# A change to a kernel

A Trainium2 kernel in raw Bass. Each change is traced through the code before it is run; then its result is given, and at the end why.

## The inputs

The reference program's inputs, by name, type and shape:

~~~text
x: float32 [32, 128, 256]
ctx_1024: float32 [32, 128, 256]
g_xattn: float32 [1]
g_ffn: float32 [1]
L0_xattn_Wi: float32 [256, 256]
L0_xattn_bi: float32 [256]
L0_xattn_Wg: float32 [256, 256]
L0_xattn_bg: float32 [256]
L0_xattn_A: float32 [256, 256]
L0_xattn_Bm: float32 [256, 256]
L0_xattn_Wo: float32 [256, 256]
L0_xattn_bo: float32 [256]
L0_xattn_decay: float32 [1, 16, 1]
L0_ffn_w_shared_in: float32 [256, 512]
L0_ffn_w_shared_out: float32 [256, 256]
L0_ffn_w1_shared: float32 [256, 512]
L0_ffn_w2: float32 [8, 256, 256]
L0_ffn_w_gate: float32 [256, 8]
L0_ffn_gate_bias: float32 [8]
~~~

## The kernel

This version passes the check below. Parts that the changes do not touch are left out, as marked.

~~~python
from contextlib import ExitStack
import concourse.bass as bass
from concourse import mybir
F32 = mybir.dt.float32
F32R = mybir.dt.float32r
F16 = mybir.dt.float16
U32 = mybir.dt.uint32
I32 = mybir.dt.int32
ALU = mybir.AluOpType
ACT = mybir.ActivationFunctionType
AX_X = mybir.AxisListType.X
P = 128
B, S, D = 32, 128, 256
KC = D // P
BLOCKS = P // 32
HEADS = 16
E = 8
STEPS = 8
HALVES = 2
J = STEPS // HALVES
TOK = STEPS * B
TILES = S // STEPS
EPS = 1e-5
WARMUP = 6
PSCALE = 256.0
XSCALE = 1024.0
HEADROOM = 32768.0
TINY = 1e-30
WO, SO, SH, W1, WGATE, W2 = range(6)
POW2 = 0x7F800000
ROUND = 8388608.0
CHUNKS = ((0, 4), (4, 4), (8, 4))
DENSE = 12
IDS = 8
def chunk_of(t):
    return next(q for q, (first, n) in enumerate(CHUNKS) if first <= t < first + n)
def last_of(q):
    return CHUNKS[q][0] + CHUNKS[q][1] - 1
def blocks_of(q):
    return 4 * CHUNKS[q][1] + E - 1
def words_of(q):
    return -(-blocks_of(q) // IDS)
def duos_of(q):
    return (blocks_of(q) + 1) // 2
def duos_before(q):
    return sum(duos_of(n) for n in range(q))
MOST_BLOCKS = max(blocks_of(q) for q in range(len(CHUNKS)))
MOST_WORDS = -(-MOST_BLOCKS // IDS)
RING = 4
PIECES = [0, 8, 16, MOST_BLOCKS]
IN_RING = [[sum(1 for n in range(duos_before(q + 1)) if n % RING == r) for r in range(RING)] for q in range(len(CHUNKS))]
def gated_layer(nc, x, ctx_in, g_xattn, g_ffn, Wi, bi, Wg, bg, A, Bm, Wo, bo, decay,
                w_shared_in, w_shared_out, w1_shared, w2, w_gate, gate_bias, out):
    with ExitStack() as stack:
        def sb(name, shape, dt=F32):
            return stack.enter_context(nc.sbuf_tensor(name, shape, dt))
        def two(name, shape, dt=F32):
            return [sb(f"{name}{n}", shape, dt) for n in range(2)]
        def one(name, shape, dt=F32):
            return [sb(name, shape, dt)] * 2
        def sem(name):
            return stack.enter_context(nc.semaphore(name))
# ... lines 63 to 136 left out
        hs_s = (sb("hs_hi", [P, KC, TOK], F16), sb("hs_lo", [P, KC, TOK], F16))
        hid_s = [(sb(f"hid_hi{n}", [P, KC, TOK], F16), sb(f"hid_lo{n}", [P, KC, TOK], F16)) for n in range(2)]
        hid_rows = [sb(f"hid_rows{n}", [P, HALVES, 2, D], F16) for n in range(6)]
        acc = [raw_sq[n] for n in ("Wi", "Wg", "Bm", "A")] + [WgT, BmT, raw_sq["Wo"], raw_sq["so"]] + raw_w2
        hid_t = [raw_wide[n][:, k, :].bitcast(F16).rearrange("p (k r) -> p k r", k=2 * KC) for n in ("sh", "w1") for k in range(KC)]
        y_sb = [squares[n][:, k, :] for n in ("sh", "w1") for k in range(KC)]
        yg = [sb(f"yg{n}", [P, HALVES, 2, D]) for n in range(4)]
        zeros = sb("zeros", [P, 2 * D], F16)
        ones16 = sb("ones16", [P, P], F16)
        upper = sb("upper", [P, P], F16)
        ones8 = sb("ones8", [P, E])
        block_at = sb("block_at", [1, MOST_WORDS * IDS])
        hots = [sb(f"hots{q}", [P, 2 * n, 2, E], F16) for q, (_, n) in enumerate(CHUNKS)]
# ... lines 150 to 154 left out
        near, rounded, needed, upto, before = (sb(n, [P, E]) for n in ("near", "rounded", "needed", "upto", "before"))
# ... lines 156 to 160 left out
        mix = sb("mix", [P, TILES, HALVES, 2])
        hrows = [nc.dram_tensor(f"hrows{n}", [MOST_BLOCKS * P, 2 * D], F16).ap() for n in range(2)]
        yrows = [nc.dram_tensor(f"yrows{n}", [MOST_BLOCKS * P, D], F32).ap() for n in range(2)]
# ... lines 164 to 193 left out
        rec = [stack.enter_context(nc.psum_tensor(f"rec{n}", [P, KC, TOK], F32)) for n in range(2)]
        bank = [stack.enter_context(nc.psum_tensor(f"bank{n}", [P, 512], F32)) for n in range(6)]
# ... lines 196 to 216 left out
        gt_ready, inp_ready, cn_ready = sem("gt_ready"), sem("inp_ready"), sem("cn_ready")
# ... lines 218 to 236 left out
        zeroed = [sem("zeroed0"), sem("zeroed1")]
        prefix_done, routing, routed = sem("prefix_done"), sem("routing"), sem("routed")
        scattered = sem("scattered")
        ht_in = [sem(f"ht_in{r}") for r in range(RING)]
        duo_done, y_ready = sem("duo_done"), sem("y_ready")
        y_out = [sem(f"y_out{r}") for r in range(RING)]
        gathered = [sem(f"gathered{r}") for r in range(4)]
        first_added, combined, mix_ready = sem("first_added"), sem("combined"), sem("mix_ready")
        top_ready, ld_ready, lt_ready = sem("top_ready"), sem("ld_ready"), sem("lt_ready")
        numden, rden_ready, ex_ready, esum_ready, rsum_ready, rsg_ready = (
            sem(n) for n in ("numden_ready", "rden_ready", "ex_ready", "esum_ready", "rsum_ready", "rsg_ready"))
        top_at_ready, chosen_ready, hot_ready, hot_w_ready, picked_ready, wts_ready = (
            sem(n) for n in ("top_at_ready", "chosen_ready", "hot_ready", "hot_w_ready", "picked_ready", "wts_ready"))
# ... lines 250 to 252 left out
        pair_used = [sem(f"pair_used{k}") for k in range(E)]
        BIASES = 16 * 2
        SMALL = 16 * 4
        B_WO, B_SO, B_INP, B_GATE, B_T2, B_LG, B_COUNT = 4, 0, 2, 3, 0, 3, 1
        B_SHA, B_SHB, B_W1A, B_W1B = 0, 1, 0, 1
        B_TX = [1, 1] + [2] * (TILES - 2)
        B_PAIR = [4, 1, 2, 5, 4, 5, 5, 1]
        def flat(t3):
            return t3.rearrange("p a b -> p (a b)")
        def halves(ap):
            return ap.rearrange("p (s b j) -> p s b j", s=HALVES, b=B)
        def by_time(ap):
            return ap.rearrange("p b (j s) -> p s b j", s=HALVES)
        def step_of(t3, t):
            return t3[:, :, :].rearrange("p c (s b j) -> p c s b j", s=HALVES, b=B)[:, :, t % HALVES, :, t // HALVES]
        class Static:
            static = True
            def n(self, m):
                return m + 1
            def steps(self, m, t):
                return STEPS * m + t
            def dma(self, m):
                return 16 * (m // 2 + 1)
            def dense(self, m):
                return DENSE <= m < TILES
            def nth(self, m):
                return m - DENSE + 1
            def pairs(self, m, n):
                return E * (m - DENSE) + n + 1
            def context(self, m):
                return 16 * BLOCKS * (m // 2 + 1)
            def has(self, m):
                return 0 <= m < TILES
            def tile(self, m):
                return m
        LAST = TILES + 3
        def run(eng, iteration):
            for i in range(1, LAST):
                iteration(i, first)
        AT = ([(i, slot) for i in (8, 9, 10, 12) for slot in (0, 2, 3, 5)] + [(13, slot) for slot in (0, 1, 2, 3, 5)]
              + [(14, slot) for slot in (0, 1, 2)] + [(16, slot) for slot in range(6) for _ in range(2)])
        DUOS = {}
        for n, at in enumerate(AT):
            DUOS.setdefault(at, []).append(n)
        START = [AT[duos_before(q)][0] for q in range(len(CHUNKS))]
        COMBINE = {12: (0,), 13: (1, 2), 14: (3,), 16: (4, 5), 17: (6, 7), 18: (8, 9, 10, 11)}
        def duo_bank(n, i, slot):
            if i < TILES:
                return bank[{0: 5, 1: 3, 2: 5, 3: 4, 5: 5}[slot]][:, :]
            return flat(rec[n % 2][:, :, :])
        def duo_chunk(n):
            q = next(q for q in range(len(CHUNKS)) if n < duos_before(q + 1))
            j = n - duos_before(q)
            return q, j, min(2, blocks_of(q) - 2 * j)
        def evacuated(i, slot):
            return max(n for at, ns in DUOS.items() if at <= (i, slot) for n in ns) + 1
        first = Static()
        block = stack.enter_context(nc.Block())
        @block.sync
        def _(sp):
            def part(t2):
                return t2[:, :].rearrange("(b j) e -> b j e", j=J)
            def load_x(m, k):
                sp.dma_start(x_sb[m % 2][:, :], x_tiles[k.tile(m)]).then_inc(x_in[m % 2], 16)
            def load_xr(i, k):
                sp.dma_start(xr_sb[i % 2][:, :], x_tiles[k.tile(i)]).then_inc(xr_in[i % 2], 16)
            def load_c(m, k):
                for i in range(BLOCKS):
                    sp.dma_start(c_sb[m % 2][32 * i:32 * (i + 1), :, :], c_tiles[k.tile(m), i]).then_inc(c_in[m % 2], 16)
            def square(n, w):
                sp.dma_start(raw_sq[n][:, :, :], w.rearrange("(k p) i -> p k i", p=P)).then_inc(load[n], 16)
# ... lines 324 to 352 left out
            def turn_rows(n):
                q, j, blocks = duo_chunk(n)
                if j == 0:
                    sp.wait_ge(scattered, 16 * 4 * (last_of(q) + 1))
                if n < RING:
                    sp.wait_ge(wide_lo, 3)
                else:
                    sp.wait_ge(duo_done, n - RING + 1)
                sp.dma_start_transpose(hid_t[n % RING][:, :, 0:blocks * P],
                                       hrows[q % 2][2 * P * j:2 * P * j + blocks * P, :]).then_inc(ht_in[n % RING], 16)
            def store_y(n):
                q, j, blocks = duo_chunk(n)
                if q >= 2 and j == 0:
                    for r in range(4):
                        sp.wait_ge(gathered[r], 64 * sum(1 for t in range(last_of(q - 2) + 1) if t % 4 == r))
                sp.wait_ge(y_ready, n + 1)
                sp.dma_start(yrows[q % 2][2 * P * j:2 * P * j + blocks * P, :].rearrange("(b p) d -> p b d", p=P),
                             y_sb[n % RING].rearrange("p (b d) -> p b d", d=D)[:, 0:blocks, :]).then_inc(y_out[n % RING], 16)
            def cleared(n, piece):
                if n == 0 and piece == 0:
                    sp.wait_ge(zeros_ready, 1)
                at = slice(PIECES[piece], PIECES[piece + 1])
                sp.dma_start(hrows[n].rearrange("(b p) d -> p b d", p=P)[:, at, :],
                             zeros[:, :].unsqueeze(1).to_broadcast([P, at.stop - at.start, 2 * D])).then_inc(zeroed[n], 16)
            def store_out(t):
                sp.wait_ge(combined, t + 1)
                sp.dma_start(o_tiles[t], acc[t][:, :, :].rearrange("p s d -> p (s d)")).then_inc(out_done[t % 2], 16)
            def iteration(i, k):
                m = i + 3
                if k.has(m):
                    sp.wait_ge(xn1_ready, k.n(m - 2))
                    load_x(m, k)
                m = i + 3
                if k.has(m):
                    sp.wait_ge(turned, k.n(m - 2))
                    load_c(m, k)
                if k.has(i):
                    if k.has(i - 2):
                        sp.wait_ge(x1_ready, k.n(i - 2))
                    load_xr(i, k)
                if i <= 6:
                    cleared((i - 1) // 3, (i - 1) % 3)
                for t in COMBINE.get(i - 1, ()):
                    store_out(t)
                for slot in range(STEPS):
                    for n in DUOS.get((i, slot), ()):
                        store_y(n)
                        if n + RING < duos_before(duo_chunk(n)[0] + 1):
                            turn_rows(n + RING)
                for q in range(len(CHUNKS)):
                    if i == START[q] - 1:
                        for n in range(RING):
                            turn_rows(duos_before(q) + n)
                if k.dense(i - 3):
                    sp.wait_ge(pair_used[E - 1], k.nth(i - 3))
                    sp.dma_start(o_tiles[i - 3], acc[i - 3][:, :, :].rearrange("p s d -> p (s d)")).then_inc(out_done[(i - 3) % 2], 16)
            run(sp, iteration)
            for t in COMBINE[LAST - 1]:
                store_out(t)
            for n in range(2):
                sp.wait_ge(out_done[n], 16 * (TILES // 2))
        @block.tensor
        def _(pe):
            def transposed(dst, src):
                for kr in range(KC):
                    for kc in range(KC):
                        last = pe.transpose(dst[:, kc * D + kr * P:kc * D + (kr + 1) * P],
                                            src[:, kr, kc * P:(kc + 1) * P], ident[:, :])
                return last
            def composed(dst, right):
                for kc in range(KC):
                    for mk in range(KC):
                        last = pe.matmul(dst[:, kc * D:(kc + 1) * D], raw_sq["Wi"][:, mk, kc * P:(kc + 1) * P],
                                         right[:, mk, :], start=(kc == 0 and mk == 0), stop=(mk == KC - 1),
                                         skip_group_check=True)
                return last
            def feature_product(dst, n, acts, start, col=0, done=None):
                w_hi, w_lo = split[n]
                a_hi, a_lo = acts
# ... lines 432 to 441 left out
            def token_product(dst, w, acts, s, start):
                a_hi, a_lo = acts
                first = start
                for kc in range(KC):
                    for a, part in ((a_hi, 0), (a_hi, 1), (a_lo, 0)):
                        last = pe.matmul(dst, a[:, kc, s * P:(s + 1) * P], w(part, kc), start=first,
                                         stop=(kc == KC - 1 and a is a_lo), skip_group_check=True)
                        first = False
                return last
# ... lines 451 to 466 left out
            def pair(n, m):
                q, s = n // 2, n % 2
                last = token_product(bank[B_PAIR[n]][:, :],
                                     lambda part, kc: split["w2"][part][:, kc, 2 * q:2 * q + 2, :].rearrange("p e c -> p (e c)"),
                                     hid_s[m % 2], s, True)
                last.then_inc(pair_done[n], 1)
# ... lines 473 to 532 left out
            def inp_product(a, k):
                if not k.has(a):
                    return
                if a == 1:
                    pe.wait_ge(inp_ready, k.n(0))
                pe.wait_ge(ret_hi, k.n(a))
                pe.wait_ge(ret_lo, k.n(a))
                feature_product(bank[B_INP], "inp", ret_s[a % 2], True).then_inc(inp_done, 1)
            def gate_product(a, k):
                if not k.has(a):
                    return
                if k.has(a - 1):
                    pe.wait_ge(gt_ready, k.n(a - 1))
                if k.has(a - 3):
                    pe.wait_ge(lg_ready, k.n(a - 3))
                if (a - 1, 1) in DUOS:
                    pe.wait_ge(y_ready, evacuated(a - 1, 1))
                feature_product(bank[B_GATE], "gate", ret_s[a % 2], True).then_inc(gate_done, 1)
            def addend_bm(a, k):
                if not k.has(a):
                    return
                pe.wait_ge(bias_in, k.n(a))
                rec_flat = flat(rec[a % 2][:, :, :])
                feature_product(rec_flat, "bm", ret_s[a % 2], False).then_inc(bm_done, 1)
            def addend_a(a, k):
                if not k.has(a):
                    return
                pe.wait_ge(cn_ready, k.n(a))
                for oc in range(KC):
                    for kc in range(KC):
                        last = pe.matmul(rec[a % 2][:, oc, :], whole_a[:, kc, oc * P:(oc + 1) * P], cn[a % 2][:, kc, :],
                                         start=False, stop=(kc == KC - 1), skip_group_check=True)
                last.then_inc(ac_done, 1)
# ... lines 566 to 630 left out
            def w1_part(d, col, dst, done, k):
                if k.dense(d):
                    feature_product(dst, "w1", xn2_s[d % 2], True, col=col).then_inc(done, 1)
                    return
                for s in range(HALVES):
                    last = token_product(dst[:, s * D:(s + 1) * D], lambda part, kc: split["w1"][part][:, kc, col:col + D],
                                         xn2_s[d % 2], s, s == 0)
                last.then_inc(done, 1)
            def duos_at(i, slot):
                for n in DUOS.get((i, slot), ()):
                    if n == 0:
                        pe.wait_ge(w2_lo, E)
                    if i >= TILES:
                        pe.wait_ge(st_ready, STEPS * TILES)
                        if AT[n - 2][0] >= TILES:
                            pe.wait_ge(y_ready, n - 1)
                    elif slot == 0:
                        if (i - 1, 5) in DUOS:
                            pe.wait_ge(y_ready, evacuated(i - 1, 5))
                    elif slot == 1:
                        pe.wait_ge(lg_ready, i - 1)
                    elif slot == 2:
                        pe.wait_ge(y_ready, evacuated(i, 0))
                    elif slot == 3:
                        pe.wait_ge(x1_ready, i)
                    else:
                        pe.wait_ge(y_ready, evacuated(i, 2))
                    duo(n, duo_bank(n, i, slot))
            def iteration(i, k):
# ... lines 660 to 671 left out
                if k.dense(e):
                    pe.wait_ge(pair_used[3], k.nth(e))
                    pair(5, e)
                recurrence(i, 1, k)
# ... lines 676 to 690 left out
                if k.dense(e):
                    pe.wait_ge(pair_used[5], k.nth(e))
                    pair(6, e)
                recurrence(i, 3, k)
# ... lines 695 to 705 left out
                if k.dense(e):
                    if k.has(d):
                        pe.wait_ge(hid_ready, k.n(d))
                    pe.wait_ge(pair_used[1], k.nth(e))
                    pair(7, e)
                recurrence(i, 4, k)
# ... lines 712 to 714 left out
                if k.dense(d):
                    if k.has(c):
                        pe.wait_ge(x1_ready, k.n(c))
                    if k.dense(e):
                        pe.wait_ge(pair_used[4], k.nth(e))
                    pe.wait_ge(hid_hi, k.n(d))
                    pe.wait_ge(hid_lo, k.n(d))
# ... lines 722 to 728 left out
                if k.dense(d):
                    if k.dense(e):
                        pe.wait_ge(pair_used[7], k.nth(e))
                    pair(1, d)
                    pe.wait_ge(inp_ready, min(k.n(a), TILES))
                    if k.dense(e):
                        pe.wait_ge(pair_used[2], k.nth(e))
                    pair(2, d)
                    if (i, 2) in DUOS and i < TILES:
                        pe.wait_ge(y_ready, evacuated(i, 2))
                    if k.dense(e):
                        pe.wait_ge(pair_used[6], k.nth(e))
                    pair(3, d)
                recurrence(i, 6, k)
                x_transposed(f, k)
                addend_a(a, k)
                if k.has(c):
# ... lines 746 to 750 left out
                if k.dense(d):
                    pe.wait_ge(pair_used[0], k.nth(d))
                    pair(4, d)
                recurrence(i, 7, k)
                if k.has(c):
# ... lines 756 to 762 left out
                    if k.dense(d):
                        pe.wait_ge(pair_used[1], k.nth(d))
                    feature_product(bank[B_SHB], "sh", xn2_s[c % 2], True, col=D).then_inc(sh_done, 1)
                    if c == 0:
                        pe.wait_ge(wide_lo, 2)
                    if k.has(a):
                        pe.wait_ge(gt_ready, k.n(a))
                    else:
                        pe.wait_ge(lg_ready, k.n(d))
                    for s in range(HALVES):
                        for kc in range(KC):
                            for v in xn2_s[c % 2]:
                                last = pe.matmul(bank[B_LG][:, s * 2 * E:(s + 1) * 2 * E], v[:, kc, s * P:(s + 1) * P],
                                                 wgate_s[:, kc, :], start=(s == 0 and kc == 0 and v is xn2_s[c % 2][0]),
                                                 stop=(kc == KC - 1 and v is xn2_s[c % 2][1]), skip_group_check=True)
                    last.then_inc(lg_done, 1)
            run(pe, iteration)
        @block.scalar
        def _(act):
            def tanh_step(i, t, k):
                if k.has(i):
                    if t == 0 and k.has(i - 2):
                        act.wait_ge(wo_done, k.n(i - 2))
                    act.wait_ge(sum_done, k.steps(i, t) + 1)
                    act.activation(step_of(state[i % 2], t), step_of(rec[i % 2], t), ACT.Tanh,
                                   scale=1.0 / PSCALE).then_inc(st_ready, 1)
# ... lines 789 to 799 left out
            def bias_set(a, k):
                if not k.has(a):
                    return
                if k.static and a == 0:
                    act.wait_ge(setup_dve, 6)
                if k.static and a == 1:
                    act.wait_ge(setup_dve, 7)
                if k.has(a - 2):
                    act.wait_ge(st_ready, k.steps(a - 2, STEPS))
                act.copy(flat(rec[a % 2][:, :, :]), flat(bm_bias[:, :, :])).then_inc(bias_in, 1)
            def wo_preset(c, k):
# ... lines 811 to 817 left out
                if (c, 3) in DUOS:
                    act.wait_ge(y_ready, evacuated(c, 3))
                if k.dense(c - 2):
                    act.wait_ge(pair_used[4], k.nth(c - 2))
                act.copy(bank[B_WO][:, :].rearrange("p (s d) -> p s d", s=HALVES),
                         bo_fold[:, :].unsqueeze(1).to_broadcast([P, HALVES, D])).then_inc(wo_bias, 1)
            def ret_high(a, k):
                if not k.has(a):
                    return
                act.wait_ge(ret_ready, k.n(a))
                if k.has(a - 1):
                    act.wait_ge(bm_done, k.n(a - 1))
                act.copy(flat(ret_s[a % 2][0][:, :, :]), flat(ret[a % 2][:, :, :])).then_inc(ret_hi, 1)
            def inp_biased(a, k):
                if not k.has(a):
                    return
                act.wait_ge(inp_done, k.n(a))
                if k.has(a - 1):
                    act.wait_ge(cn_ready, k.n(a - 1))
                for kc in range(KC):
                    last = act.activation(inp[a % 2][:, kc, :], bank[B_INP][:, kc * TOK:(kc + 1) * TOK],
                                          ACT.Identity, bias=cols[:, kc:kc + 1])
                last.then_inc(inp_ready, 1)
            def gate_tanh(a, k):
                if not k.has(a):
# ... lines 843 to 870 left out
            def w2_high(e):
                act.wait_ge(load["w2"], 16 * E)
                act.wait_ge(scale_chain, 20)
                act.mul(raw_w2[e][:, :, :], raw_w2[e][:, :, :], scale[:, W2:W2 + 1]).then_inc(scaled, 1)
                act.wait_ge(scaled, e + 4)
                act.copy(split["w2"][0][:, :, e, :], raw_w2[e][:, :, :]).then_inc(ffn2_hi, 1)
# ... lines 877 to 929 left out
            tanh_step(0, 7, first)
            def y_evacuated(i, slot):
                for n in DUOS.get((i, slot), ()):
                    act.wait_ge(duo_done, n + 1)
                    if n < RING:
                        act.wait_ge(wsum_done, 3)
                    else:
                        act.wait_ge(y_out[n % RING], 16 * (n // RING))
                    cols = slice(0, duo_chunk(n)[2] * D)
                    act.copy(y_sb[n % RING][:, cols], duo_bank(n, i, slot)[:, cols]).then_inc(y_ready, 1)
            def y_evacuated_at(i, spot):
                if i < TILES:
                    slots = {2: (0, 1), 3: (2,), 5: (3,), 6: (5,)}.get(spot, ())
                else:
                    slots = (spot - 1,)
                for slot in slots:
                    y_evacuated(i, slot)
            def iteration(i, k):
                a, c, d, f = i + 1, i - 1, i - 2, i + 2
# ... lines 949 to 971 left out
                tanh_step(i, 2, k)
                y_evacuated_at(i, 2)
                bias_set(a, k)
                if i == 1:
                    act.wait_ge(scaled, 3)
                    act.copy(flat(split["w1"][0][:, :, :]), flat(raw_wide["w1"][:, :, :])).then_inc(wide_hi, 1)
                if 3 <= i <= 6:
                    w2_high(2 * (i - 3))
                tanh_step(i, 3, k)
                inp_biased(a, k)
                if k.has(d):
                    act.wait_ge(hid_ready, k.n(d))
                    if k.dense(d):
                        if k.dense(d - 2):
                            act.wait_ge(pair_done[E - 1], k.nth(d - 2))
                        act.copy(flat(hid_s[d % 2][0][:, :, :]), flat(hid[:, :, :])).then_inc(hid_hi, 1)
                    else:
# ... lines 989 to 1014 left out
                tanh_step(i, 7, k)
                if k.has(c):
                    act.wait_ge(sha_done, k.n(c))
                    if k.has(c - 1):
                        act.wait_ge(hs_ready, k.n(c - 1))
                    act.activation(flat(sil_s[:, :, :]), bank[B_SHA][:, :], ACT.Silu, scale=in_un[:, 0:1]).then_inc(sil_s_ready, 1)
                if 3 <= i <= 6:
                    w2_high(2 * (i - 3) + 1)
            run(act, iteration)
        @block.vector
        def _(dve):
            def low(n, whole, hi, signal):
                dve.tensor_tensor(n, whole, hi.bitcast(F32) if hi.dtype == F32R else hi, ALU.subtract).then_inc(signal, 1)
            def weight_max(n, w, names):
                dve.wait_ge(load[n], names)
                dve.tensor_reduce(wmax[:, w:w + 1], {"Wo": raw_sq["Wo"], "so": raw_sq["so"], "sh": raw_wide["sh"], "w1": raw_wide["w1"],
                                                     "wgate": raw_wgate}[n][:, :, :].rearrange("p k d -> p (k d)"),
                                  AX_X, ALU.max, apply_absolute_value=True).then_inc(wmax_ready, 1)
            def expert_max(e):
                dve.wait_ge(load["w2"], 16 * E)
                dve.tensor_reduce(w2max[:, e:e + 1], flat(raw_w2[e][:, :, :]), AX_X, ALU.max,
                                  apply_absolute_value=True).then_inc(wmax_ready, 1)
            def power_scales(lo, hi, n, sums):
                cols = slice(lo, hi)
                dve.tensor_scalar(wsum[:, cols], sums[:, cols], TINY, None, ALU.max).then_inc(scale_chain, 1)
                dve.wait_ge(scale_chain, n + 1)
                dve.reciprocal(wsum[:, cols], wsum[:, cols]).then_inc(scale_chain, 1)
                dve.wait_ge(scale_chain, n + 2)
                dve.tensor_scalar(scale[:, cols].bitcast(I32), wsum[:, cols].bitcast(I32), POW2, None, ALU.bitwise_and).then_inc(scale_chain, 1)
                dve.wait_ge(scale_chain, n + 3)
                dve.tensor_scalar(scale[:, cols], scale[:, cols], HEADROOM, None, ALU.mult).then_inc(scale_chain, 1)
                dve.wait_ge(scale_chain, n + 4)
                dve.reciprocal(unscale[:, cols], scale[:, cols]).then_inc(scale_chain, 1)
# ... lines 1048 to 1065 left out
            def add_pair(n, m, k):
# ... lines 1067 to 1069 left out
                o = acc[m][:, s, :]
                dve.wait_ge(pair_done[n], k.nth(m))
                dve.wait_ge(acc_ready, k.n(m))
                if n >= 2:
                    dve.wait_ge(pair_used[n - 2], k.nth(m))
                dve.scalar_tensor_tensor(out=o, in0=bank[B_PAIR[n]][:, 0:D], scalar=wts[m % 2][:, s, 2 * q:2 * q + 1],
                                         in1=o, op0=ALU.mult, op1=ALU.add).then_inc(pair_half, 1)
                dve.wait_ge(pair_half, k.pairs(m, n))
                dve.scalar_tensor_tensor(out=o, in0=bank[B_PAIR[n]][:, D:2 * D], scalar=wts[m % 2][:, s, 2 * q + 1:2 * q + 2],
                                         in1=o, op0=ALU.mult, op1=ALU.add).then_inc(pair_used[n], 1)
            def combine_first(t):
                dve.wait_ge(gathered[t % 4], 64 * (t // 4 + 1))
                dve.wait_ge(mix_ready, t + 1)
                dve.wait_ge(acc_ready, t + 1)
                for s in range(HALVES):
                    last = dve.scalar_tensor_tensor(out=acc[t][:, s, :], in0=yg[t % 4][:, s, 0, :], scalar=mix[:, t, s, 0:1],
                                                    in1=acc[t][:, s, :], op0=ALU.mult, op1=ALU.add)
                last.then_inc(first_added, 1)
            def combine_second(t):
                dve.wait_ge(first_added, t + 1)
                for s in range(HALVES):
                    last = dve.scalar_tensor_tensor(out=acc[t][:, s, :], in0=yg[t % 4][:, s, 1, :], scalar=mix[:, t, s, 1:2],
                                                    in1=acc[t][:, s, :], op0=ALU.mult, op1=ALU.add)
                last.then_inc(combined, 1)
            def places(q):
                n, base = 2 * CHUNKS[q][1], 7 * q
                pre = bank[B_COUNT]
                dve.wait_ge(prefix_done, q + 1)
                dve.tensor_scalar(near[:, :], pre[:, n * E:(n + 1) * E], 1.0 / P, (P - 1) / (2.0 * P), ALU.mult, ALU.add).then_inc(routing, 1)
                dve.wait_ge(routing, base + 1)
                dve.tensor_scalar(rounded[:, :], near[:, :], ROUND, None, ALU.add).then_inc(routing, 1)
                dve.wait_ge(routing, base + 2)
                dve.tensor_scalar(needed[:, :], rounded[:, :], -ROUND, None, ALU.add).then_inc(routing, 1)
                dve.wait_ge(routing, base + 3)
                dve.tensor_tensor_scan(upto[:, :], ones8[:, :], needed[:, :], 0.0, ALU.mult, ALU.add).then_inc(routing, 1)
                dve.wait_ge(routing, base + 4)
                dve.tensor_tensor(before[:, :], upto[:, :], needed[:, :], ALU.subtract).then_inc(routing, 1)
                blocks = words_of(q) * IDS
                dve.wait_ge(pattern, 1)
                dve.tensor_tensor(reached[:, 0:blocks, :], block_at[:, 0:blocks].unsqueeze(2).to_broadcast([1, blocks, E]),
                                  upto[0:1, :].unsqueeze(1).to_broadcast([1, blocks, E]), ALU.is_ge).then_inc(routing, 1)
                dve.wait_ge(routing, base + 5)
                dve.scalar_tensor_tensor(out=place[:, 0:n, :], in0=before[:, :].unsqueeze(1).to_broadcast([P, n, E]), scalar=float(P),
                                         in1=pre[:, 0:n * E].rearrange("p (g e) -> p g e", g=n),
                                         op0=ALU.mult, op1=ALU.add).then_inc(routing, 1)
# ... lines 1115 to 1136 left out
            def context_turned(a, k):
                if not k.has(a):
                    return
                if k.has(a - 1):
                    dve.wait_ge(c2_ready, k.n(a - 1))
                dve.wait_ge(c_in[a % 2], k.context(a))
                dve.transpose(flat(c_turned[:, :, :]), flat(c_sb[a % 2][:, :, :])).then_inc(turned, 1)
            def scanned(a, k):
                if not k.has(a):
                    return
                dve.wait_ge(c2_ready, k.n(a))
                dve.tensor_tensor_scan(r[a % 2][:, :, :, :].rearrange("p c b t -> p (c b t)"),
                                       dmask[:, :, :, :].rearrange("p c b t -> p (c b t)"),
                                       c2[a % 2][:, :, :, :].rearrange("p c b t -> p (c b t)"),
                                       0.0, ALU.mult, ALU.add).then_inc(r_ready, 1)
# ... lines 1152 to 1162 left out
            def ret_low(a, k):
                if not k.has(a):
                    return
                dve.wait_ge(ret_hi, k.n(a))
                dve.wait_ge(ret_ready, k.n(a))
                if k.has(a - 1):
                    dve.wait_ge(bm_done, k.n(a - 1))
                low(flat(ret_s[a % 2][1][:, :, :]), flat(ret[a % 2][:, :, :]), flat(ret_s[a % 2][0][:, :, :]), ret_lo)
            def blend(a, k):
                if not k.has(a):
                    return
                dve.wait_ge(inp_ready, k.n(a))
                dve.wait_ge(gt_ready, k.n(a))
                if k.has(a - 1):
                    dve.wait_ge(ac_done, k.n(a - 1))
                dve.scalar_tensor_tensor(out=flat(cn[a % 2][:, :, :]), in0=flat(gt[a % 2][:, :, :]), scalar=-1.0,
                                         in1=flat(inp[a % 2][:, :, :]), op0=ALU.add, op1=ALU.mult).then_inc(cn_ready, 1)
            def projected(c, k):
                if not k.has(c):
                    return
                dve.wait_ge(wo_done, k.n(c))
                dve.wait_ge(xr_in[c % 2], k.dma(c))
                dve.scalar_tensor_tensor(out=x1[c % 2][:, :, :].rearrange("p s d -> p (s d)"), in0=bank[B_WO][:, :],
                                         scalar=unscale[:, WO:WO + 1], in1=xr_sb[c % 2][:, :],
                                         op0=ALU.mult, op1=ALU.add).then_inc(x1_ready, 1)
            def x_stats(f, k):
                if not k.has(f):
                    return
                dve.wait_ge(x_in[f % 2], k.dma(f))
                for s in range(HALVES):
                    last = dve.bn_stats(st1[f % 2][:, s, :], x_sb[f % 2][:, s * D:(s + 1) * D])
                last.then_inc(ln1_stats, 1)
            def x_aggregate(f, k):
                if not k.has(f):
                    return
                for s in range(HALVES):
                    last = dve.bn_aggr(mv1[f % 2][:, s, :], st1[f % 2][:, s, :])
                last.then_inc(ln1_aggr, 1)
            def x_variance(f, k):
                if not k.has(f):
                    return
                dve.wait_ge(ln1_aggr, k.n(f))
                dve.tensor_scalar(ve1[f % 2][:, :], mv1[f % 2][:, :, 1], EPS, None, ALU.add)
                dve.tensor_scalar(nm1[f % 2][:, :], mv1[f % 2][:, :, 0], -1.0, None, ALU.mult).then_inc(ln1_var, 1)
            def first_moments(f):
                x_stats(f, first)
                dve.wait_ge(ln1_stats, first.n(f))
                x_aggregate(f, first)
                x_variance(f, first)
# ... lines 1212 to 1294 left out
            def expert_scales():
                dve.wait_ge(wsum_done, 4)
                power_scales(W2, W2 + 1, 16, bank[5])
                dve.wait_ge(scale_chain, 21)
                dve.tensor_tensor(out_un[:, 1:2], unhidden[:, 1:2], unscale[:, W2:W2 + 1], ALU.mult).then_inc(scale_chain, 1)
                dve.wait_ge(scale_chain, 22)
                dve.tensor_tensor(tgf_un[:, :], out_un[:, 1:2], tgf, ALU.mult).then_inc(scale_chain, 1)
                dve.wait_ge(scale_chain, 23)
            def odds(d, k):
                if not k.has(d):
                    return
                dve.wait_ge(numden, k.n(d))
                dve.reciprocal(rden[:, :, :], den[:, :, :]).then_inc(rden_ready, 1)
                dve.wait_ge(rden_ready, k.n(d))
                dve.tensor_tensor(ex[:, :, :], num[:, :, :], rden[:, :, :], ALU.mult).then_inc(ex_ready, 1)
                dve.wait_ge(ex_ready, k.n(d))
                dve.tensor_reduce(esum[:, :], ex[:, :, :], AX_X, ALU.add).then_inc(esum_ready, 1)
# ... lines 1312 to 1500 left out
        def _(pool):
# ... lines 1502 to 1506 left out
            def low(n, whole, hi, signal):
                pool.tensor_tensor(n, whole, hi, ALU.subtract).then_inc(signal, 1)
            def x_rstd(f, k):
                if not k.has(f):
                    return
                pool.wait_ge(ln1_var, k.n(f))
                pool.tensor_tensor(rs1[f % 2][:, :], ve1[f % 2][:, :], minus_half[:, :], ALU.pow).then_inc(ln1_rstd, 1)
                pool.wait_ge(ln1_rstd, k.n(f))
                pool.tensor_tensor(nr1[f % 2][:, :], nm1[f % 2][:, :], rs1[f % 2][:, :], ALU.mult).then_inc(ln1_shift, 1)
            def w2_low(e):
                pool.wait_ge(ffn2_hi, e + 2)
                low(split["w2"][1][:, :, e, :], raw_w2[e][:, :, :], split["w2"][0][:, :, e, :], w2_lo)
# ... lines 1519 to 1544 left out
            low(flat(split["w1"][1][:, :, :]), flat(raw_wide["w1"][:, :, :]), flat(split["w1"][0][:, :, :]), wide_lo)
            def scatter(t, s, pick):
                q = chunk_of(t)
                if t == CHUNKS[q][0] and s == 0 and pick == 0:
                    pool.wait_ge(zeroed[q % 2], 16 * (len(PIECES) - 1))
                    pool.wait_ge(routed, 7 * q + 5)
                    if q >= 2:
                        for r in range(RING):
                            pool.wait_ge(ht_in[r], 16 * IN_RING[q - 2][r])
                at = (2 * (t - CHUNKS[q][0]) + s) * 2 + pick
                pool.indirect_dma_start(hrows[q % 2], bass.IndirectOffsetOnAxis(ap=slots_i[q][:, at:at + 1], axis=0),
                                        hid_rows[t % 6][:, s, :, :].rearrange("p a d -> p (a d)"), None,
                                        bounds_check=blocks_of(q) * P - 1, oob_is_err=False).then_inc(scattered, 16)
            def gather(t, s, pick):
                q = chunk_of(t)
                if t == CHUNKS[q][0] and s == 0 and pick == 0:
                    for r in range(RING):
                        pool.wait_ge(y_out[r], 16 * IN_RING[q][r])
                if t >= 4 and s == 0 and pick == 0:
                    pool.wait_ge(combined, t - 3)
                at = (2 * (t - CHUNKS[q][0]) + s) * 2 + pick
                pool.indirect_dma_start(yg[t % 4][:, s, pick, :], None, yrows[q % 2],
                                        bass.IndirectOffsetOnAxis(ap=slots_i[q][:, at:at + 1], axis=0),
                                        bounds_check=blocks_of(q) * P - 1, oob_is_err=False).then_inc(gathered[t % 4], 16)
            SCATTERS, GATHERS = {}, {}
            def spread(plan, tiles, spots):
                rows = [(t, s, pick) for t in tiles for s in range(HALVES) for pick in range(2)]
                for row, at in zip(rows, spots, strict=True):
                    plan.setdefault(at, []).append(row)
            def slots(*iterations, each=1):
                return [(i, t) for i in iterations for t in range(STEPS) for _ in range(each)]
            spread(SCATTERS, range(0, 4), slots(6, 7))
            spread(SCATTERS, range(4, 8), slots(10, 11))
            spread(GATHERS, range(0, 4), slots(12, 13))
            spread(SCATTERS, range(8, 12), slots(14, 15))
            spread(GATHERS, range(4, 8), slots(16, each=2))
            spread(GATHERS, range(8, 12), slots(17, each=2))
            def moves(i, t):
                if i < TILES and ((i, t) in SCATTERS or (i, t) in GATHERS):
                    pool.wait_ge(st_ready, STEPS * i + t + 1)
                for row in SCATTERS.get((i, t), ()):
                    scatter(*row)
                for row in GATHERS.get((i, t), ()):
                    gather(*row)
            def iteration(i, k):
                c, d, f = i - 1, i - 2, i + 2
                moves(i, 0)
                moves(i, 1)
                if k.has(d) and d < TILES - 1:
                    pool.wait_ge(hs_hi, k.n(d))
                    if k.has(d - 1):
                        pool.wait_ge(so_done, k.n(d - 1))
                    low(flat(hs_s[1][:, :, :]), flat(hs[:, :, :]), flat(hs_s[0][:, :, :]), hs_lo)
                moves(i, 2)
                x_rstd(f, k)
                moves(i, 3)
                if k.has(c):
                    pool.wait_ge(ln2_var, k.n(c))
                    pool.tensor_tensor(rs2[c % 2][:, :], ve2[c % 2][:, :], minus_half[:, :], ALU.pow).then_inc(ln2_rstd, 1)
                    pool.wait_ge(ln2_rstd, k.n(c))
                    pool.tensor_tensor(nr2[c % 2][:, :], nm2[c % 2][:, :], rs2[c % 2][:, :], ALU.mult).then_inc(ln2_shift, 1)
                if k.has(d) and d < TILES - 1:
                    pool.wait_ge(hid_hi, k.n(d))
                    if k.dense(d):
                        if k.dense(d - 2):
                            pool.wait_ge(pair_done[E - 1], k.nth(d - 2))
                        low(flat(hid_s[d % 2][1][:, :, :]), flat(hid[:, :, :]), flat(hid_s[d % 2][0][:, :, :]), hid_lo)
                    else:
                        low(hid_rows[d % 6][:, :, 1, :], hid[:, :, :], hid_rows[d % 6][:, :, 0, :], hid_lo)
                moves(i, 4)
                if 3 <= i <= 6:
                    w2_low(2 * (i - 3))
                    w2_low(2 * (i - 3) + 1)
                for t in range(5, STEPS):
                    moves(i, t)
            run(pool, iteration)
_INS = ["x", "ctx_1024", "g_xattn", "g_ffn", "L0_xattn_Wi", "L0_xattn_bi", "L0_xattn_Wg", "L0_xattn_bg", "L0_xattn_A",
        "L0_xattn_Bm", "L0_xattn_Wo", "L0_xattn_bo", "L0_xattn_decay", "L0_ffn_w_shared_in", "L0_ffn_w_shared_out",
        "L0_ffn_w1_shared", "L0_ffn_w2", "L0_ffn_w_gate", "L0_ffn_gate_bias"]
_OUTS = [((B, S, D), "float32")]
def kernel(**inputs):
# ... lines 1626 to 1631 left out
    for name in _INS:
        a = _np.ascontiguousarray(inputs[name])
        arrays[f"in_{name}_dram"] = a
        args.append(nc.dram_tensor(f"in_{name}_dram", a.shape, _mybir.dt.from_np(a.dtype), kind="ExternalInput").ap())
    for i, (shape, dtype) in enumerate(_OUTS):
        dt = _mybir.dt.from_np(_np.dtype(dtype))
        args.append(nc.dram_tensor(f"out_{i}_dram", shape, dt, kind="ExternalOutput").ap())
# ... lines 1639 to 1642 left out
~~~

## The check

Each version is built for the chip and then run in the instruction-level simulator with its race detector on. The run must end, and the outputs must be finite and agree with the reference within bounds. A version can fail by a data race, a semaphore race, a deadlock, NaN or inf, wrong values, a read of memory that it has not written, or a refusal by the build. The simulator fills memory that was never written with NaN and refuses most reads of bytes that still belong to an earlier tile. The race detector takes semaphore waits and drains, with what follows from them, as order. Queue order serves between TensorE's matmuls and transposes, except in the row-tile case below; on another engine it does not order a compute instruction's write after an earlier compute instruction's read, whatever the distance. It also counts as data races, when nothing orders them, two engines on one PSUM bank and 32-partition quadrant, reads included; two matmuls from different row tiles of one tiling mode into one bank and quadrant; and two Pool instructions in which different Q7 cores both read or both write the same 16 partitions, the cores being counted from each operand's start partition. A wait on an engine's compute instruction covers its earlier compute instructions. Most reads of SBUF or PSUM bytes last written under another tensor's name are refused, padding included.

## Change 1, to the kernel above

~~~diff
--- before.py
+++ after.py
@@ -29,8 +29,9 @@
 WO, SO, SH, W1, WGATE, W2 = range(6)
 POW2 = 0x7F800000
 ROUND = 8388608.0
-CHUNKS = ((0, 4), (4, 4), (8, 4))
-DENSE = 12
+CHUNKS = ((0, 3), (3, 4), (7, 4))
+DENSE = 11
+FETCHED = 6
 IDS = 8
 def chunk_of(t):
     return next(q for q, (first, n) in enumerate(CHUNKS) if first <= t < first + n)
@@ -140,7 +141,7 @@
         acc = [raw_sq[n] for n in ("Wi", "Wg", "Bm", "A")] + [WgT, BmT, raw_sq["Wo"], raw_sq["so"]] + raw_w2
         hid_t = [raw_wide[n][:, k, :].bitcast(F16).rearrange("p (k r) -> p k r", k=2 * KC) for n in ("sh", "w1") for k in range(KC)]
         y_sb = [squares[n][:, k, :] for n in ("sh", "w1") for k in range(KC)]
-        yg = [sb(f"yg{n}", [P, HALVES, 2, D]) for n in range(4)]
+        yg = [sb(f"yg{n}", [P, HALVES, 2, D]) for n in range(FETCHED)]
         zeros = sb("zeros", [P, 2 * D], F16)
         ones16 = sb("ones16", [P, P], F16)
         upper = sb("upper", [P, P], F16)
@@ -240,7 +241,7 @@
         ht_in = [sem(f"ht_in{r}") for r in range(RING)]
         duo_done, y_ready = sem("duo_done"), sem("y_ready")
         y_out = [sem(f"y_out{r}") for r in range(RING)]
-        gathered = [sem(f"gathered{r}") for r in range(4)]
+        gathered = [sem(f"gathered{r}") for r in range(FETCHED)]
         first_added, combined, mix_ready = sem("first_added"), sem("combined"), sem("mix_ready")
         top_ready, ld_ready, lt_ready = sem("top_ready"), sem("ld_ready"), sem("lt_ready")
         numden, rden_ready, ex_ready, esum_ready, rsum_ready, rsg_ready = (
@@ -289,15 +290,18 @@
         def run(eng, iteration):
             for i in range(1, LAST):
                 iteration(i, first)
-        AT = ([(i, slot) for i in (8, 9, 10, 12) for slot in (0, 2, 3, 5)] + [(13, slot) for slot in (0, 1, 2, 3, 5)]
-              + [(14, slot) for slot in (0, 1, 2)] + [(16, slot) for slot in range(6) for _ in range(2)])
+        AT = ([(i, slot) for i in (7, 8) for slot in (0, 1, 2, 3, 5)] + [(11, slot) for slot in (2, 3, 5)]
+              + [(12, slot) for slot in (0, 1, 2, 3, 5)] + [(13, slot) for slot in (0, 1, 2)] + [(14, 1)]
+              + [(15, slot) for slot in (1, 2, 4)] + [(16, slot) for slot in range(5) for _ in range(2)][:9])
         DUOS = {}
         for n, at in enumerate(AT):
             DUOS.setdefault(at, []).append(n)
         START = [AT[duos_before(q)][0] for q in range(len(CHUNKS))]
-        COMBINE = {12: (0,), 13: (1, 2), 14: (3,), 16: (4, 5), 17: (6, 7), 18: (8, 9, 10, 11)}
+        COMBINE = {11: (0,), 12: (1, 2), 16: (3, 4), 17: (5, 6), 18: (7, 8, 9, 10)}
         def duo_bank(n, i, slot):
             if i < TILES:
+                if i == TILES - 1:
+                    return bank[{1: 3, 2: 2, 4: 3}[slot]][:, :]
                 return bank[{0: 5, 1: 3, 2: 5, 3: 4, 5: 5}[slot]][:, :]
             return flat(rec[n % 2][:, :, :])
         def duo_chunk(n):
@@ -363,8 +367,8 @@
             def store_y(n):
                 q, j, blocks = duo_chunk(n)
                 if q >= 2 and j == 0:
-                    for r in range(4):
-                        sp.wait_ge(gathered[r], 64 * sum(1 for t in range(last_of(q - 2) + 1) if t % 4 == r))
+                    for r in range(FETCHED):
+                        sp.wait_ge(gathered[r], 64 * sum(1 for t in range(last_of(q - 2) + 1) if t % FETCHED == r))
                 sp.wait_ge(y_ready, n + 1)
                 sp.dma_start(yrows[q % 2][2 * P * j:2 * P * j + blocks * P, :].rearrange("(b p) d -> p b d", p=P),
                              y_sb[n % RING].rearrange("p (b d) -> p b d", d=D)[:, 0:blocks, :]).then_inc(y_out[n % RING], 16)
@@ -649,8 +653,16 @@
                             pe.wait_ge(y_ready, evacuated(i - 1, 5))
                     elif slot == 1:
                         pe.wait_ge(lg_ready, i - 1)
+                    elif i == TILES - 1 and slot == 2:
+                        pe.wait_ge(inp_ready, TILES)
+                        pe.wait_ge(pair_used[2], first.nth(i - 3))
+                    elif i == TILES - 1 and slot == 4:
+                        pe.wait_ge(y_ready, evacuated(i, 1))
+                    elif slot == 2 and (i, 0) in DUOS:
+                        pe.wait_ge(y_ready, evacuated(i, 0))
                     elif slot == 2:
-                        pe.wait_ge(y_ready, evacuated(i, 0))
+                        if (i - 1, 5) in DUOS:
+                            pe.wait_ge(y_ready, evacuated(i - 1, 5))
                     elif slot == 3:
                         pe.wait_ge(x1_ready, i)
                     else:
@@ -733,9 +745,9 @@
                     pe.wait_ge(inp_ready, min(k.n(a), TILES))
                     if k.dense(e):
                         pe.wait_ge(pair_used[2], k.nth(e))
-                    pair(2, d)
                     if (i, 2) in DUOS and i < TILES:
                         pe.wait_ge(y_ready, evacuated(i, 2))
+                    pair(2, d)
                     if k.dense(e):
                         pe.wait_ge(pair_used[6], k.nth(e))
                     pair(3, d)
@@ -769,6 +781,7 @@
                         pe.wait_ge(gt_ready, k.n(a))
                     else:
                         pe.wait_ge(lg_ready, k.n(d))
+                        pe.wait_ge(y_ready, evacuated(TILES - 1, 4))
                     for s in range(HALVES):
                         for kc in range(KC):
                             for v in xn2_s[c % 2]:
@@ -939,7 +952,7 @@
                     act.copy(y_sb[n % RING][:, cols], duo_bank(n, i, slot)[:, cols]).then_inc(y_ready, 1)
             def y_evacuated_at(i, spot):
                 if i < TILES:
-                    slots = {2: (0, 1), 3: (2,), 5: (3,), 6: (5,)}.get(spot, ())
+                    slots = {2: (0, 1), 3: (2,), 5: (3, 4), 6: (5,)}.get(spot, ())
                 else:
                     slots = (spot - 1,)
                 for slot in slots:
@@ -975,8 +988,8 @@
                 if i == 1:
                     act.wait_ge(scaled, 3)
                     act.copy(flat(split["w1"][0][:, :, :]), flat(raw_wide["w1"][:, :, :])).then_inc(wide_hi, 1)
-                if 3 <= i <= 6:
-                    w2_high(2 * (i - 3))
+                if 2 <= i <= 5:
+                    w2_high(2 * (i - 2))
                 tanh_step(i, 3, k)
                 inp_biased(a, k)
                 if k.has(d):
@@ -1018,8 +1031,8 @@
                     if k.has(c - 1):
                         act.wait_ge(hs_ready, k.n(c - 1))
                     act.activation(flat(sil_s[:, :, :]), bank[B_SHA][:, :], ACT.Silu, scale=in_un[:, 0:1]).then_inc(sil_s_ready, 1)
-                if 3 <= i <= 6:
-                    w2_high(2 * (i - 3) + 1)
+                if 2 <= i <= 5:
+                    w2_high(2 * (i - 2) + 1)
             run(act, iteration)
         @block.vector
         def _(dve):
@@ -1078,17 +1091,17 @@
                 dve.scalar_tensor_tensor(out=o, in0=bank[B_PAIR[n]][:, D:2 * D], scalar=wts[m % 2][:, s, 2 * q + 1:2 * q + 2],
                                          in1=o, op0=ALU.mult, op1=ALU.add).then_inc(pair_used[n], 1)
             def combine_first(t):
-                dve.wait_ge(gathered[t % 4], 64 * (t // 4 + 1))
+                dve.wait_ge(gathered[t % FETCHED], 64 * (t // FETCHED + 1))
                 dve.wait_ge(mix_ready, t + 1)
                 dve.wait_ge(acc_ready, t + 1)
                 for s in range(HALVES):
-                    last = dve.scalar_tensor_tensor(out=acc[t][:, s, :], in0=yg[t % 4][:, s, 0, :], scalar=mix[:, t, s, 0:1],
+                    last = dve.scalar_tensor_tensor(out=acc[t][:, s, :], in0=yg[t % FETCHED][:, s, 0, :], scalar=mix[:, t, s, 0:1],
                                                     in1=acc[t][:, s, :], op0=ALU.mult, op1=ALU.add)
                 last.then_inc(first_added, 1)
             def combine_second(t):
                 dve.wait_ge(first_added, t + 1)
                 for s in range(HALVES):
-                    last = dve.scalar_tensor_tensor(out=acc[t][:, s, :], in0=yg[t % 4][:, s, 1, :], scalar=mix[:, t, s, 1:2],
+                    last = dve.scalar_tensor_tensor(out=acc[t][:, s, :], in0=yg[t % FETCHED][:, s, 1, :], scalar=mix[:, t, s, 1:2],
                                                     in1=acc[t][:, s, :], op0=ALU.mult, op1=ALU.add)
                 last.then_inc(combined, 1)
             def places(q):
@@ -1560,12 +1573,12 @@
                 if t == CHUNKS[q][0] and s == 0 and pick == 0:
                     for r in range(RING):
                         pool.wait_ge(y_out[r], 16 * IN_RING[q][r])
-                if t >= 4 and s == 0 and pick == 0:
-                    pool.wait_ge(combined, t - 3)
+                if t >= FETCHED and s == 0 and pick == 0:
+                    pool.wait_ge(combined, t - FETCHED + 1)
                 at = (2 * (t - CHUNKS[q][0]) + s) * 2 + pick
-                pool.indirect_dma_start(yg[t % 4][:, s, pick, :], None, yrows[q % 2],
+                pool.indirect_dma_start(yg[t % FETCHED][:, s, pick, :], None, yrows[q % 2][0:blocks_of(q) * P, :],
                                         bass.IndirectOffsetOnAxis(ap=slots_i[q][:, at:at + 1], axis=0),
-                                        bounds_check=blocks_of(q) * P - 1, oob_is_err=False).then_inc(gathered[t % 4], 16)
+                                        bounds_check=blocks_of(q) * P - 1, oob_is_err=False).then_inc(gathered[t % FETCHED], 16)
             SCATTERS, GATHERS = {}, {}
             def spread(plan, tiles, spots):
                 rows = [(t, s, pick) for t in tiles for s in range(HALVES) for pick in range(2)]
@@ -1573,18 +1586,24 @@
                     plan.setdefault(at, []).append(row)
             def slots(*iterations, each=1):
                 return [(i, t) for i in iterations for t in range(STEPS) for _ in range(each)]
-            spread(SCATTERS, range(0, 4), slots(6, 7))
-            spread(SCATTERS, range(4, 8), slots(10, 11))
-            spread(GATHERS, range(0, 4), slots(12, 13))
-            spread(SCATTERS, range(8, 12), slots(14, 15))
-            spread(GATHERS, range(4, 8), slots(16, each=2))
-            spread(GATHERS, range(8, 12), slots(17, each=2))
+            spread(SCATTERS, range(0, 3), slots(5, 6)[:12])
+            spread(SCATTERS, range(3, 7), slots(9, 10))
+            spread(GATHERS, range(0, 3), slots(11, 12)[:12])
+            spread(SCATTERS, range(7, 11), slots(13, 14))
+            spread(GATHERS, range(3, 5), slots(15))
+            spread(GATHERS, range(5, 7), slots(16))
+            spread(GATHERS, range(7, 11), slots(17, each=2))
+            def two_ago(t, s, pick):
+                n = 4 * t + 2 * s + pick - 2
+                pool.wait_ge(gathered[n // 4 % FETCHED], 64 * (n // 4 // FETCHED) + 16 * (n % 4 + 1))
             def moves(i, t):
                 if i < TILES and ((i, t) in SCATTERS or (i, t) in GATHERS):
                     pool.wait_ge(st_ready, STEPS * i + t + 1)
                 for row in SCATTERS.get((i, t), ()):
                     scatter(*row)
                 for row in GATHERS.get((i, t), ()):
+                    if i >= TILES:
+                        two_ago(*row)
                     gather(*row)
             def iteration(i, k):
                 c, d, f = i - 1, i - 2, i + 2
@@ -1612,9 +1631,9 @@
                     else:
                         low(hid_rows[d % 6][:, :, 1, :], hid[:, :, :], hid_rows[d % 6][:, :, 0, :], hid_lo)
                 moves(i, 4)
-                if 3 <= i <= 6:
-                    w2_low(2 * (i - 3))
-                    w2_low(2 * (i - 3) + 1)
+                if 2 <= i <= 5:
+                    w2_low(2 * (i - 2))
+                    w2_low(2 * (i - 2) + 1)
                 for t in range(5, STEPS):
                     moves(i, t)
             run(pool, iteration)
~~~

### Trace

**Step 1, hunks in order.**
- `CHUNKS`, `DENSE = 11`, `FETCHED = 6`: chunk edges, dense tiles, all duo and block counts.
- `yg` and `gathered`: rings of 4 become 6.
- `AT`, `COMBINE`, `duo_bank`: duo times; at i = 15 banks 3, 2, 3.
- `store_y`: its gathered waits, modulo 6.
- `duos_at`: new guards for (15,2), (15,4) and slot 2 without slot 0.
- PE: the `evacuated(i, 2)` wait moves before `pair(2, d)`; `lg` gains a wait.
- ScalarE: slot 4 is evacuated at spot 5; `w2_high` at i = 2..5.
- `combine_*`, `gather`: ring 6; `yrows` sliced to the chunk's blocks.
- `SCATTERS`, `GATHERS`: new times; `two_ago` before gathers at i >= 16.
- `w2_low` at i = 2..5.

**Step 2, counts.** `blocks_of` gives 19, 23, 23, and `duos_of` gives 10, 12, 12, so 34. `AT` has 10 + 3 + 5 + 3 + 1 + 3 + 9 = 34. `START` is [7, 11, 15]. `MOST_BLOCKS` stays 23, so `PIECES` still covers `hrows`. Chunk 0 writes only 19 blocks of `yrows[0]`, and the gather source is sliced to 19 blocks, so its operand names no unwritten rows. Scatter spots number 12, 16, 16 for 3, 4, 4 tiles. Gather spots number 12, 8, 8, 16 for 3, 2, 2, 4 tiles. All `strict=True` zips match.

**Step 3, does bank 3 conflict at i = 15?** Duo 22 at (15,1) waits `lg_ready >= 14`, the logits of tile 13 from i = 14. Duo 24 at (15,4) waits `evacuated(15, 1)` = 23. The next bank 3 writer is the `lg` product of tile 14; its else branch waits `y_ready >= evacuated(15, 4)` = 25. ScalarE evacuates slot 4 at spot 5, behind no PE work that needs slot 7. `gate_product(16)` does not exist. At (14,1), `gate_product(15)` waits `evacuated(14, 1)`. Bank 3 is ordered.

**Step 4, bank 2 at (15,2).** Its users in the printed lines are `B_INP` and pair 2. The duo waits `inp_ready >= 16` and `pair_used[2] >= nth(12)` = 2, the last earlier readers. `pair(2, 13)` now comes after the wait on `evacuated(15, 2)`. The moved line serves exactly this. At i = 13, duo (13,2) is on bank 5 and `pair(3, 11)` is after the same wait. No conflict here.

**Step 5, slot 2 at i = 11.** Neither (11,0) nor (10,5) is in `DUOS`, so no wait is made; bank 5 was last used at (8,5). Duo 10 cannot run before its transpose, issued by SP at the end of i = 10. SP's `store_y(9)` at (8,5) has waited `y_ready >= 10`, which precedes that transpose. The partly omitted `duo` must wait `ht_in`; on that footing the old read is ordered.

**Step 6, rings of y and transposed rows.** Duo 22 is evacuated into `y_sb[2]` after `y_out[2] >= 16 * 5`: stores 2, 6, 10, 14, 18. `turn_rows(22)` at i = 14 waits scattered >= 704, all 11 tiles, and `duo_done >= 19`; `turn_rows(25)` waits 22, met by (14,1). Chunk 2 scatters into `hrows[0]` wait the chunk 0 totals of `ht_in`. `store_y(22)` waits `gathered[0..2] >= 64`. Can gather 6, also on `gathered[0]`, satisfy that wait? It first needs `combined >= 1`, which itself needs `gathered[0] >= 64`. No.

**Step 7, gather buffers.** Tile 6 reuses `yg[0]` after `combined >= 1`; tile 10 reuses `yg[4]` after `combined >= 5`, tile 4, combined at i = 16. `combined` rises in order of t. `COMBINE` holds 0..10 once each, and 11..15 leave through the dense store, so `out_done` ends at 128 each. The calls in the vector iteration are left out.

**Step 8, the w2 work one iteration earlier.** `w2_high(0)` at i = 2 waits `scale_chain >= 20`. `expert_scales` supplies that count, but its call lies in omitted lines, so a cycle can be neither shown nor excluded. Duo 0 at (7,0) waits `w2_lo >= 8`, produced at i = 5.

**Step 9, space.** `yg` grows by 2 × 4096 = 8192 bytes per partition. The total cannot be formed.

**Step 10, `two_ago`.** Its line is `pool.wait_ge(gathered[n // 4 % FETCHED], 64 * (n // 4 // FETCHED) + 16 * (n % 4 + 1))`. First trip: gather (5,0,0) at (16,0) is number 20, so n = 18, tile 4, and the wait is `gathered[4] >= 48`. The increments on `gathered[4]` come from gathers 16, 17, 18, 19, each 16, issued at (15,4..7). Is gather 19 held until 18 has landed? `moves` at i = 15 waits only `st_ready`, and `two_ago` runs only for i >= TILES. All four may be in flight, so 16, 17 and 19 can make 48 while 18 is open.

**Step 11, does it heal later?** Gather 21 waits n = 19, `gathered[4] >= 64`, a full total. Gather 22 waits n = 20, `gathered[5] >= 16`; gather 21 is already issued on `gathered[5]` and can supply 16 alone. Gather 23 waits for 32 with 22 in flight. At i = 17 the same holds: gather (7,0,2nd), number 30, waits n = 28, `gathered[1] >= 64 + 16`, with 29 in flight. Three of every four waits are partial counts.

**Step 12, does the queue order them?** All are issued from Pool. The Trainium skill, in DMA: Bandwidth & Descriptors, says DMAs through one engine or queue may finish writes out of order, and that two in flight sharing one semaphore let a wait pass early; it asks for one semaphore per slot in flight. Existing waits fit that: `ht_in` and `y_out` have one per ring slot, and `gathered` was only waited at multiples of 64. The new wait does not protect data, since `combine_first` still waits the full 64; the fault is in the semaphore alone.

**Step 13, weighing.** Banks, rings and counts close. What remains is the partial wait in `two_ago`, first met at (16,0) with `gathered[4] >= 48`, which different increments can meet. It does not depend on hidden lines, except on how strictly the detector treats DMAs of one queue. Space and the placement of `expert_scales` are lesser unknowns. The forecast is a semaphore race.

Verdict before the run: it fails with a semaphore race (chance of passing: 35 in 100).

### Result

The version failed with a semaphore race.

~~~text
SemaphoreRace: Pool (I-11006) waits for semaphore $211 gathered4 >= 48, which can be met by Pool (I-10991) (incremented it to 16), Pool (I-10995) (incremented it to 32), Pool (I-10999) (incremented it to 48) and also by Pool (I-10995) (incremented it to 32), Pool (I-10999) (incremented it to 48), Pool (I-11003) (incremented it to 64): on hardware the wait may pass after either.
~~~

## Trying a fix

Steps 10 and 11 found this: the wait `gathered4 >= 48` is `two_ago` at (16,0), and I-10991, I-10995, I-10999 and I-11003 are gathers 16 to 19. A repair must count every issued increment; waiting at `pick == 0` for all earlier gathers still leaves at most two in flight.

~~~diff
--- before.py
+++ after.py
@@ -1595,6 +1595,7 @@
             spread(GATHERS, range(7, 11), slots(17, each=2))
             def two_ago(t, s, pick):
-                n = 4 * t + 2 * s + pick - 2
-                pool.wait_ge(gathered[n // 4 % FETCHED], 64 * (n // 4 // FETCHED) + 16 * (n % 4 + 1))
+                if pick == 0:
+                    n = 4 * t + 2 * s - 1
+                    pool.wait_ge(gathered[n // 4 % FETCHED], 64 * (n // 4 // FETCHED) + 16 * (n % 4 + 1))
             def moves(i, t):
                 if i < TILES and ((i, t) in SCATTERS or (i, t) in GATHERS):
~~~

Gather 20 waits for `gathered[4] >= 64`; gather 22 waits for `gathered[5] >= 32` when only 20 and 21 can have raised it. At i = 17 the counts 96 and 128 likewise need every increment issued so far. Later increments on the same semaphore follow the wait in Pool's order. Nothing waited for is issued later, so no cycle arises, and space is unchanged. The risk is a second fault in left-out lines that the first one hid. Chance of passing: 77 in 100.

The patched version passed the check.

The run confirms that the build accepts the patch and that the check finds no race or deadlock; it was not run on a chip. It cures the fault. It gives up some overlap: a pair now starts only after both gathers of the pair before it, where `two_ago` let gather n run beside n - 1. "At most two in flight" holds only among gathers 20 and later: at i = 15 `moves` waits only `st_ready`, so all four of gathers 16 to 19 may be in flight. "A repair must count every issued increment" is too narrow: a semaphore for each gather in flight would also do.

## Why change 1 failed

The deciding rule is in the message and in the Trainium skill (DMA: Bandwidth & Descriptors). Before the change, the printed waits on `gathered` asked only for whole multiples of 64.

On a chip the wait could pass early too, but the printed code rests no data on it: `combine_first` and `store_y` wait full multiples of 64 and buffer reuse waits `combined`. It only paces the gathers. Whether it also guards descriptor space is not shown and not run.

The trace in hindsight. Step 10 decided it, with the right wait and count. Step 12 gave the right rule and saw that data stays guarded.

Step 4 is false in "Its users in the printed lines are B_INP and pair 2": `B_TX = [1, 1] + [2] * (TILES - 2)` also puts the x transposes of tiles 2 to 15 on bank 2. The last, f = 15, falls at i = 13, before the duo at (15,2).

Step 11 is false in "gather (7,0,2nd), number 30": that row is 29 and waits `gathered[0] >= 128`, a full total; number 30 is (7,1,0), and it waits 80.

Steps 5, 7 and 8 rested partly on left-out lines. The patched version changes only the waits in `two_ago`, so for the check it settles the space and `expert_scales` doubts.

To carry over. When a change adds a wait that counts DMAs on a shared semaphore, list every increment already issued at that point; unless the wait needs all of them, or those it leaves out are ordered after the ones it counts, it does not show that one particular DMA landed.
